# A change to a kernel

A Trainium2 kernel in Tile. Each change is traced through the code before it is run; then its result is given, and at the end why.

## The inputs

From the reference program:

~~~python
kernel_name = 'mk_gnn_preln_d1_gnn_r8_07dfc9'
def setup_inputs(seed: int=0):
    np.random.seed(seed)
    _w = jnp.asarray
    def _rec_inputs():
        import jax
        import jax.numpy as jnp
        _gk = jax.random.key(seed)
        x = -8.776e-05 + 1 * jax.random.normal(jax.random.fold_in(_gk, 1), (2500, 256), jnp.float32)
        src = jax.random.randint(jax.random.fold_in(_gk, 2), (80000,), 0, 2500, jnp.int32)
        dst = jax.random.randint(jax.random.fold_in(_gk, 3), (80000,), 0, 2500, jnp.int32)
        _o = jnp.argsort(dst, stable=True)
        src = src[_o]
        dst = dst[_o]
        return (x, src, dst)
    x, src, dst = _rec_inputs()
    def _L0_gnn_setup():
        import jax, jax.numpy as jnp
        import numpy as np
        N = 2500
        E = 40000
        DIN = 256
        DOUT = 256
        L = 3
        def _edge_conv(x, src, dst, W, b):
            xi = x[dst]
            xj = x[src]
            m = jnp.concatenate([xi, xj - xi], axis=-1) @ W + b
            s = jax.ops.segment_sum(m, dst, num_segments=N)
            cnt = jax.ops.segment_sum(jnp.ones((dst.shape[0],), m.dtype), dst, num_segments=N)
            return s / jnp.maximum(cnt, 1.0)[:, None]
        key = jax.random.key(seed)
        ks = jax.random.split(key, 4 + 2 * L)
        x = jax.random.normal(ks[0], (N, DIN), dtype=jnp.float32)
        edge_index = jax.random.randint(ks[1], (2, E), 0, N, dtype=jnp.int64)
        scale = 0.05
        inp = {'x': x, 'edge_index': edge_index}
        din = DIN
        for l in range(L):
            inp[f'W{l}'] = jax.random.normal(ks[2 + l], (2 * din, DOUT), dtype=jnp.float32) * scale
            inp[f'b{l}'] = jnp.zeros((DOUT,), dtype=jnp.float32)
            din = DOUT
        cat_dim = DIN + L * DOUT
        inp['Wf'] = jax.random.normal(ks[2 + L], (cat_dim, DOUT), dtype=jnp.float32) * scale
        inp['bf'] = jnp.zeros((DOUT,), dtype=jnp.float32)
        return inp
    _L0_gnn_all = _L0_gnn_setup()
    _L0_gnn_in = {k: v for k, v in _L0_gnn_all.items() if k in ('W0', 'b0', 'W1', 'b1', 'W2', 'b2', 'Wf', 'bf')}
    del _L0_gnn_all
    return {'x': x, 'src': src, 'dst': dst, 'L0_gnn_W0': _L0_gnn_in['W0'], 'L0_gnn_b0': _L0_gnn_in['b0'], 'L0_gnn_W1': _L0_gnn_in['W1'], 'L0_gnn_b1': _L0_gnn_in['b1'], 'L0_gnn_W2': _L0_gnn_in['W2'], 'L0_gnn_b2': _L0_gnn_in['b2'], 'L0_gnn_Wf': _L0_gnn_in['Wf'], 'L0_gnn_bf': _L0_gnn_in['bf']}
~~~

## The kernel

This version passes the check below. Parts that the changes do not touch are left out, as marked.

~~~python
from contextlib import ExitStack
import concourse.bass as bass
import concourse.tile as tile
from concourse import mybir
from concourse.masks import make_identity
from concourse._compat import with_exitstack
F32 = mybir.dt.float32
I32 = mybir.dt.int32
AF = mybir.ActivationFunctionType
OP = mybir.AluOpType
PSUM = bass.MemoryType.PSUM
DRAM = bass.MemoryType.DRAM
@with_exitstack
def general(ctx: ExitStack, tc: tile.TileContext, x, src, dst, Ws, bs, Wf, bf, out):
    nc = tc.nc
    P = 128
    N, D = x.shape
    E = src.shape[0]
    NT = (N + P - 1) // P
    NP = NT * P
    LAST = N - (NT - 1) * P
    L = len(Ws)
    DC = D // P
# ... lines 24 to 26 left out
    EB = J * P
    G = 512
    NG = NP // G
    TG = G // P
# ... lines 31 to 33 left out
    assert E == NCH * P and NCH == NB * J and NP % G == 0 and NT % KL == 0 and EB < BIG
    assert CELLS + EB < 2 ** 24
    const = ctx.enter_context(tc.tile_pool(name="const", bufs=1))
    dram = ctx.enter_context(tc.tile_pool(name="dram", bufs=1, space=DRAM))
    ps_big = ctx.enter_context(tc.tile_pool(name="ps_big", bufs=2, space=PSUM))
    ps_one = ctx.enter_context(tc.tile_pool(name="ps_one", bufs=1, space=PSUM))
    ps_mix = ctx.enter_context(tc.tile_pool(name="ps_mix", bufs=2, space=PSUM))
    work = ctx.enter_context(tc.tile_pool(name="work", bufs=2))
    at = dram.tile([CELLS + EB, 1], F32, name="at")
    build = ctx.enter_context(ExitStack())
    bpool = build.enter_context(tc.tile_pool(name="build", bufs=1))
    bwork = build.enter_context(tc.tile_pool(name="bwork", bufs=3))
    src_i = bpool.tile([P, NCH], I32, name="src_i")
    dst_i = bpool.tile([P, NCH], I32, name="dst_i")
# ... lines 48 to 56 left out
    ident = const.tile([P, P], F32, name="ident")
    make_identity(nc, ident)
    ones = const.tile([P, 1], F32, name="ones")
    nc.vector.memset(ones, 1.0)
    acc = const.tile([P, NT, D], F32, name="acc")
    nc.vector.memset(acc[:, NT - 1, :], 0.0)
    xr = x[0:(NT - 1) * P, :].rearrange("(k p) d -> p k d", p=P)
    for a in range(0, NT - 1, KL):
        b = min(a + KL, NT - 1)
        nc.scalar.dma_start(acc[:, a:b, :], xr[:, a:b, :])
    nc.scalar.dma_start(acc[:LAST, NT - 1, :], x[(NT - 1) * P:N, :])
    def row_of(v, name):
        t = const.tile([P, D], F32, name=name)
        nc.scalar.dma_start(t, bass.AP(tensor=v.tensor, offset=v.offset, ap=[[0, P], [1, D]]))
        return t
    wf_sb = const.tile([P, (L + 1) * DC, D], F32, name="wf_sb")
    nc.scalar.dma_start(wf_sb, Wf.rearrange("(c p) d -> p c d", p=P))
    bf_sb = row_of(bf, "bf_sb")
    w_sb, b_sb = [], []
    for l in range(L):
        w = const.tile([P, 2 * DC, D], F32, name=f"w{l}")
        nc.scalar.dma_start(w, Ws[l].rearrange("(c p) d -> p c d", p=P))
        w_sb.append(w)
        b_sb.append(row_of(bs[l], f"b{l}"))
    order = bpool.tile([P, EB], I32, name="order")
    nc.gpsimd.iota(order, pattern=[[1, EB]], base=0, channel_multiplier=-1)
    spare_i = bpool.tile([P, J], I32, name="spare_i")
    nc.gpsimd.iota(spare_i, pattern=[[P, J]], base=CELLS, channel_multiplier=1)
# ... lines 85 to 87 left out
    for j in range(J):
        nc.vector.tensor_scalar(weight[:, j, :], order, float(j * P), BIG, op0=OP.is_lt, op1=OP.mult)
        nc.vector.tensor_scalar(weight[:, j, :], weight[:, j, :], 1.0, None, op0=OP.add)
    key = bpool.tile([P, NCH], F32, name="key")
    nc.vector.scalar_tensor_tensor(key, src_i, float(NP), dst_i, op0=OP.mult, op1=OP.add)
    past = bpool.tile([P, NB, J], F32, name="past")
    for j in range(J):
        nc.vector.tensor_scalar(past[:, :, j], key.rearrange("p (b j) -> p b j", j=J)[:, :, j],
                                spare[:, j:j + 1], None, op0=OP.subtract)
# ... lines 97 to 102 left out
    def count_block(b):
        row = ps_big.tile([P, 2, G], F32, name="big").rearrange("p a n -> p (a n)")
        for j in range(J):
            c = b * J + j
            nc.tensor.transpose(row[:, j * P:(j + 1) * P], key[:, c:c + 1].to_broadcast([P, P]), ident)
        found = bwork.tile([P, J], F32, name="found")
        for j in range(J):
            c = b * J + j
            junk = bwork.tile([P, EB], F32, name="junk", bufs=1)
            nc.vector.scalar_tensor_tensor(junk, row[:, :EB], key[:, c:c + 1], weight[:, j, :],
                                           op0=OP.is_equal, op1=OP.mult, accum_out=found[:, j:j + 1])
        cell = bwork.tile([P, J], F32, name="cell")
        nc.vector.scalar_tensor_tensor(cell, found, BIG, past[:, b, :], op0=OP.is_lt, op1=OP.mult)
        cell_i = bwork.tile([P, J], I32, name="cell_i")
        nc.vector.tensor_add(cell_i, cell, spare)
        adds = []
        for j in range(J):
            d = nc.gpsimd.indirect_dma_start(
                out=at[:, :], out_offset=bass.IndirectOffsetOnAxis(ap=cell_i[:, j:j + 1], axis=0),
                in_=found[:, j:j + 1], in_offset=None, compute_op=OP.add)
# ... lines 123 to 125 left out
            adds.append(d)
        latest[:] = adds
    h = [const.tile([P, NT, D], F32, name=f"h{i}") for i in range(2)]
    hT = const.tile([P, DC, NP], F32, name="hT")
    def take(l, t):
        ht = h[l % 2][:, t, :]
        pt = ps_one.tile([P, DC, P], F32, name="pt")
        for c in range(DC):
            nc.tensor.transpose(pt[:, c, :], ht[:, c * P:(c + 1) * P], ident)
        nc.scalar.copy(hT[:, :, t * P:(t + 1) * P], pt)
        pf = ps_one.tile([P, D], F32, name="pf")
        for c in range(DC):
            nc.tensor.matmul(pf, hT[:, c, t * P:(t + 1) * P], wf_sb[:, l * DC + c, :],
                             start=(c == 0), stop=(c == DC - 1))
        nc.vector.tensor_add(acc[:, t, :], acc[:, t, :], pf)
        if l == L:
            n = P if t < NT - 1 else LAST
            nc.scalar.dma_start(out[t * P:t * P + n, :], acc[:n, t, :])
    def normalize(t):
        stats = work.tile([P, 6], F32, name="stats")
        nc.vector.bn_stats(stats, acc[:, t, :])
        mv = work.tile([P, 2], F32, name="mv")
        nc.vector.bn_aggr(mv, stats)
        rs = work.tile([P, 1], F32, name="rs")
        nc.vector.tensor_scalar(rs, mv[:, 1:2], 1e-5, None, op0=OP.add)
        nc.scalar.activation(rs, rs, AF.Sqrt)
        nc.vector.reciprocal(rs, rs)
        n = work.tile([P, D], F32, name="n")
        nc.vector.tensor_scalar(n, acc[:, t, :], mv[:, 0:1], rs, op0=OP.subtract, op1=OP.mult)
        nc.scalar.activation(h[0][:, t, :], n, AF.Relu)
        nc.vector.tensor_add(acc[:, t, :], acc[:, t, :], bf_sb)
    wd = [const.tile([P, DC, D], F32, name=f"wd{l}") for l in range(L)]
    for b in range(NB):
        count_block(b)
        if b == 0:
            for l in range(L):
                nc.vector.tensor_sub(wd[l], w_sb[l][:, :DC, :], w_sb[l][:, DC:, :])
        if b < NT:
            normalize(b)
            take(0, b)
    build.close()
    counts = at[0:CELLS, :].rearrange("(k p n) o -> p k (n o)", p=P, n=NP)
    stream = ctx.enter_context(tc.tile_pool(name="stream", bufs=4))
    some = const.tile([P, NT], F32, name="some")
    share = const.tile([P, NT], F32, name="share")
    def group(l, g):
        hl, hn = h[l % 2], h[(l + 1) % 2]
        pa = ps_big.tile([P, 2, G], F32, name="big")
        if l == 0:
            total = work.tile([P, G], F32, name="total")
        for q in range(0, NT, KL):
            a = stream.tile([P, KL, G], F32, name="a")
            behind(nc.sync.dma_start(a, counts[:, q:q + KL, g * G:(g + 1) * G]))
            for k in range(q, q + KL):
                for c in range(DC):
                    nc.tensor.matmul(pa[:, c, :], hl[:, k, c * P:(c + 1) * P], a[:, k - q, :],
                                     start=(k == 0), stop=(k == NT - 1))
                if l == 0:
                    if k == 0:
                        nc.vector.tensor_copy(total, a[:, 0, :])
                    else:
                        nc.vector.tensor_add(total, total, a[:, k - q, :])
        agg = work.tile([P, DC, G], F32, name="agg")
        nc.vector.tensor_copy(agg[:, 0, :], pa[:, 0, :])
        nc.scalar.copy(agg[:, 1, :], pa[:, 1, :])
        if l == 0:
            pc = ps_one.tile([P, D], F32, name="pf")
            for s in range(TG):
                nc.tensor.matmul(pc[:, s:s + 1], total[:, s * P:(s + 1) * P], ones, start=True, stop=True)
            ts = slice(g * TG, (g + 1) * TG)
            nc.vector.tensor_scalar(some[:, ts], pc[:, :TG], 1.0, None, op0=OP.min)
            nc.vector.tensor_scalar(share[:, ts], pc[:, :TG], 1.0, None, op0=OP.max)
            nc.vector.reciprocal(share[:, ts], share[:, ts])
        for s in range(TG):
            t = g * TG + s
            pm = ps_mix.tile([P, 2, D], F32, name="pm")
            for c in range(DC):
                nc.tensor.matmul(pm[:, 0, :], hT[:, c, t * P:(t + 1) * P], wd[l][:, c, :],
                                 start=(c == 0), stop=(c == DC - 1))
            for c in range(DC):
                nc.tensor.matmul(pm[:, 1, :], agg[:, c, s * P:(s + 1) * P], w_sb[l][:, DC + c, :],
                                 start=(c == 0), stop=(c == DC - 1))
            m = work.tile([P, D], F32, name="m")
            nc.vector.tensor_add(m, pm[:, 0, :], b_sb[l])
            nc.vector.scalar_tensor_tensor(m, pm[:, 1, :], share[:, t:t + 1], m, op0=OP.mult, op1=OP.add)
            nc.scalar.activation(hn[:, t, :], m, AF.Relu, scale=some[:, t:t + 1])
            take(l + 1, t)
    for l in range(L):
        for g in range(NG):
# ... lines 215 to 220 stand in the diff
        pass
def weave(one, n_one, two, n_two):
    i = j = 0
    while one is not None or two is not None:
        if two is None or (one is not None and i * n_two <= j * n_one):
            if next(one, DONE) is DONE:
                one = None
            i += 1
        else:
            if next(two, DONE) is DONE:
                two = None
            j += 1
def chain(*its):
    for it in its:
        yield from it
@with_exitstack
# ... lines 237 to 242 stand in the diff
    NT = (N + P - 1) // P
    NP = NT * P
    LAST = N - (NT - 1) * P
    L = len(Ws)
    DC = D // P
    R = E // P
    W = 6
    CH = 2
    S = 8
    CAP = CH * P
    NW = (N + W - 1) // W
    NV = NW * W
# ... lines 255 to 263 stand in the diff
    assert E == P * R and NV <= NP and BW * NB <= 512 and G <= 512 and CAP <= 256
    assert E + P < 2 ** 24 and NV - (NT - 1) * P <= PAD < P and D == DC * P
    const = ctx.enter_context(tc.tile_pool(name="const", bufs=1))
    dram = ctx.enter_context(tc.tile_pool(name="wdram", bufs=1, space=DRAM))
    ps_agg = ctx.enter_context(tc.tile_pool(name="ps_agg", bufs=2, space=PSUM))
    ps = ctx.enter_context(tc.tile_pool(name="ps", bufs=4, space=PSUM))
    wpool = ctx.enter_context(tc.tile_pool(name="wpool", bufs=2))
    hot = ctx.enter_context(tc.tile_pool(name="hot", bufs=2))
    def bank():
        return ps.tile([P, 512], F32, name="bank")
    def two_banks():
        return ps_agg.tile([P, DC, 512], F32, name="pa")
    acc = const.tile([P, NT, D], F32, name="acc")
    hT = const.tile([P, DC, NP], F32, name="hT")
    zh = const.tile([P, NT, D], F32R, name="zh")
    zl = const.tile([P, NT, D], F32R, name="zl")
    key_m = const.tile([P, NW, CH, 4], BF16, name="key_m")
    key_n = const.tile([P, NW, CH, 4], BF16, name="key_n")
    away = const.tile([P, WG, CAP], BF16, name="away")
    cnt = const.tile([P, NV], BF16, name="cnt")
    share = const.tile([P, NT], F32, name="share")
    brow = const.tile([P, L, D], F32, name="brow")
    bf_sb = const.tile([P, D], F32, name="bf_sb")
    ident = const.tile([P, P], F32, name="ident")
    ones = const.tile([P, 1], F32, name="ones")
# ... lines 289 to 300 stand in the diff
    SP.dma_start(first_i, dst.rearrange("(p c) -> p c", p=P)[:, 0:1])
    DVE.memset(acc[:, NT - 1, :], 0.0)
    xr = x[0:(NT - 1) * P, :].rearrange("(k p) d -> p k d", p=P)
    def load_x(queue, a, b):
# ... lines 305 to 327 stand in the diff
    lim_i = pp.tile([P, WG], I32, name="lim_i")
    POOL.iota(lim_i, pattern=[[P * W, WG]], base=0, channel_multiplier=W)
# ... lines 330 to 342 stand in the diff
    blk = pp.tile([P, WG], F32, name="blk")
    blk_i = pp.tile([P, WG], I32, name="blk_i")
    base = pp.tile([P, WG], F32, name="base")
    start_f = pp.tile([P, WG], F32, name="start_f")
    start_i = pp.tile([P, WG], I32, name="start_i")
    first = pp.tile([P, 1], F32, name="first")
    dst_rows = dst.rearrange("(p c) -> p c", p=P)
    src_e = src.rearrange("(e o) -> e o", o=1)
    dst_e = dst.rearrange("(e o) -> e o", o=1)
# ... lines 352 to 399 stand in the diff
        pt = bank()
        for q, k in enumerate((km, kn)):
            for j in range(CH):
                PE.transpose(pt[:, q * CAP + j * P:q * CAP + (j + 1) * P], k[:, j * P:(j + 1) * P], ident)
        for q, to in enumerate((key_m, key_n)):
            ACT.copy(to[:, i * P:i * P + n, :, :].rearrange("p n j r -> p j n r"),
                     pt[:, q * CAP:(q + 1) * CAP].rearrange("p (j n) -> p j n", j=CH)[:, :, :n]
# ... lines 407 to 419 stand in the diff
        part = deg_dram[i * PW:min((i + 1) * PW, NV)]
        ACT.dma_start(cnt[:, i * PW:min((i + 1) * PW, NV)],
                     bass.AP(tensor=part.tensor, offset=part.offset, ap=[[0, P], [1, min(PW, NV - i * PW)]]))
        yield
    def shares():
        cnt_n = hot.tile([P, NT], BF16, name="cnt_n")
        ACT.dma_start(cnt_n, deg_dram[0:NP].rearrange("(t p) -> p t", p=P))
        found = hot.tile([P, 1], F32, name="found")
        DVE.reduce_sum(found, deg.rearrange("p i c -> p (i c)"), axis=mybir.AxisListType.X)
        pf = bank()
        PE.matmul(pf[0:1, 0:1], found, ones, start=True, stop=True)
        DVE.tensor_scalar(missing, pf[0:1, 0:1], float(E), None, op0=OP.not_equal)
        yield
        some = hot.tile([P, NT], F32, name="some")
        DVE.tensor_scalar(share, cnt_n, 1.0, None, op0=OP.max)
        DVE.reciprocal(share, share)
        DVE.tensor_scalar(some, cnt_n, 1.0, None, op0=OP.min)
        DVE.tensor_mul(share, share, some)
        yield
    mv = pp.tile([P, NT, 2], F32, name="mv")
    rs = pp.tile([P, NT], F32, name="rs")
    off = pp.tile([P, NT], F32, name="off")
    def stats(b):
# ... lines 443 to 463 stand in the diff
                 pt[:, :, :D].rearrange("p i (c n) -> p i c n", c=DC))
    def nodes_split(l, t):
        pz = bank()
        for c in range(DC):
            PE.matmul(pz[:, :D], hT[:, c, t * P:(t + 1) * P], ws[l][1][:, c, :],
                      start=(c == 0), stop=(c == DC - 1))
        sc = share[:, t:t + 1]
        if t == NT - 1:
            zf = hot.tile([P, D], F32, name="zf")
            if l:
                DVE.scalar_tensor_tensor(zf, pz[:, :D], sc, brow[:, l, :], op0=OP.mult, op1=OP.add)
            else:
                DVE.tensor_add(zf, pz[:, :D], brow[:, l, :])
            ACT.copy(zh[:, t, :], zf)
            DVE.tensor_sub(zl[:, t, :], zf, zh[:, t, :].bitcast(F32))
        elif l:
# ... lines 480 to 508 stand in the diff
            one_m = hot.tile([P, BW * CH, P], BF16, name="one_m")
            one_n = hot.tile([P, BW * CH, NB], BF16, name="one_n")
            k = nb * CH
            for one, iota, keys_, m in ((one_m, iota_m, key_m, P), (one_n, iota_n, key_n, NB)):
                DVE.tensor_tensor(
                    one[:, :k, :].rearrange("p k (m r) -> p k m r", r=4),
                    iota.rearrange("p (m r) -> p m r", r=4).unsqueeze(1).to_broadcast([P, k, m // 4, 4]),
                    keys_[:, ws_, :, :].rearrange("p w j r -> p (w j) r").unsqueeze(2).to_broadcast([P, k, m // 4, 4]),
                    op=OP.is_equal)
            pb = bank()
            for w in range(nb):
                for j in range(CH):
                    PE.matmul(pb[:, w * NB:(w + 1) * NB], one_m[:, w * CH + j, :], one_n[:, w * CH + j, :],
                              start=(j == 0), stop=(j == CH - 1))
            ACT.copy(
                a[:, :, s * W:(s + nb) * W].rearrange("p t (w c) -> p t w c", c=W),
                pb[:, :nb * NB].rearrange("p (w t c) -> p t w c", w=nb, c=W))
            yield
        POOL.tensor_copy(a[PAD:PAD + 1, NT - 1, :n], cnt[PAD:PAD + 1, c0:c0 + n])
        SP.dma_start(a_dram[g][:, :, :n], a[:, :, :n].bitcast(F32))
        yield
    def load_a(g):
        a = new_a(g)
        n = group_of(g)[1]
        SP.dma_start(a[:, :, :n].bitcast(F32), a_dram[g][:, :, :n])
        return a
# ... lines 535 to 555 stand in the diff
    stats(0)
    next(find)
    scales(0)
# ... lines 559 to 642 stand in the diff
                del tiles[g]
                tiles[groups[j + 2]] = load_a(groups[j + 2])
    for t in range(NT):
        final(L, t)
def gnn_kernel(tc: tile.TileContext, x, src, dst, Ws, bs, Wf, bf, out):
    nc = tc.nc
    with tc.tile_pool(name="flag", bufs=1) as flag:
        missing = flag.tile([1, 1], I32, name="missing")
        by_windows(tc, x, src, dst, Ws, bs, Wf, bf, out, missing)
        again = nc.values_load(missing, min_val=0, max_val=1)
        with tc.If(again > 0):
            general(tc, x, src, dst, Ws, bs, Wf, bf, out)
_LAYERS = 3
_INS = ["x", "src", "dst"] + [f"L0_gnn_{n}{l}" for l in range(_LAYERS) for n in "Wb"] + ["L0_gnn_Wf", "L0_gnn_bf"]
def kernel(**inputs):
    import numpy as _np
    import concourse.bacc as _bacc
    import concourse.tile as _tile
    from concourse import mybir as _mybir
    from concourse.bass_utils import run_bass_kernel_spmd as _run
    nc = _bacc.Bacc("TRN2", target_bir_lowering=False, num_devices=1)
    arrays, aps = {}, {}
    for name in _INS:
        a = _np.ascontiguousarray(inputs[name])
        arrays[f"in_{name}_dram"] = a
        aps[name] = nc.dram_tensor(f"in_{name}_dram", a.shape, _mybir.dt.from_np(a.dtype), kind="ExternalInput").ap()
    shape = tuple(inputs["x"].shape)
    out = nc.dram_tensor("out_0_dram", shape, _mybir.dt.float32, kind="ExternalOutput").ap()
    with _tile.TileContext(nc) as tc:
        gnn_kernel(tc, aps["x"], aps["src"], aps["dst"],
                   [aps[f"L0_gnn_W{l}"] for l in range(_LAYERS)], [aps[f"L0_gnn_b{l}"] for l in range(_LAYERS)],
                   aps["L0_gnn_Wf"], aps["L0_gnn_bf"], out)
    r = _run(nc, [arrays], core_ids=[0])
    return r.results[0]["out_0_dram"]
~~~

## The check

Each version is built for the chip and then run in the instruction-level simulator with its race detector on. The run must end, and the outputs must be finite and agree with the reference within bounds. A version can fail by a data race, a semaphore race, a deadlock, NaN or inf, wrong values, a read of memory that it has not written, or a refusal by the build. The simulator fills memory that was never written with NaN and refuses most reads of bytes that still belong to an earlier tile. Tile gives a tile its slot at its first write; tiles of one tag take their slots in the order in which the code first writes them, while other ready work may be reordered; a deadlock over slots is found when the kernel is built.

## Change 1, to the kernel above

~~~diff
--- before.py
+++ after.py
@@ -215,6 +215,14 @@
             group(l, g)
 F32R = mybir.dt.float32r
 BF16 = mybir.dt.bfloat16
+class InOrder:
+    def __init__(self, tc, engine):
+        self.tc, self.engine = tc, engine
+    def __getattr__(self, name):
+        call = getattr(self.engine, name)
+        def ordered(*args, **kwargs):
+            return self.tc.keep_in_program_order(call(*args, **kwargs))
+        return ordered
 DONE = object()
 def run(it):
     for _ in it:
@@ -237,6 +245,7 @@
 def by_windows(ctx: ExitStack, tc: tile.TileContext, x, src, dst, Ws, bs, Wf, bf, out, missing):
     nc = tc.nc
     PE, DVE, ACT, POOL, SP = nc.tensor, nc.vector, nc.scalar, nc.gpsimd, nc.sync
+    DVEo = InOrder(tc, DVE)
     P = 128
     N, D = x.shape
     E = src.shape[0]
@@ -255,9 +264,11 @@
     WG = (NW + P - 1) // P
     NB = NT * W
     BW = 4
-    GW = 84
-    G = GW * W
-    NG = (NV + G - 1) // G
+    GWS = [42]
+    while sum(GWS) < NW:
+        GWS.append(min(84, NW - sum(GWS)))
+    G = max(GWS) * W
+    NG = len(GWS)
     FAR = 1024.0
     PAD = 96
     assert NP * FAR < 2 ** 24 and W <= S and NT * S <= 256
@@ -289,12 +300,15 @@
     iota_m = const.tile([P, P], BF16, name="iota_m")
     iota_n = const.tile([P, NB], BF16, name="iota_n")
     deg = const.tile([P, WG, W], F32, name="deg")
+    gsum = const.tile([P, WG, W + 2], F32, name="gsum")
+    nc_ = const.tile([P, W + 2], F32, name="nc_")
     deg_b = const.tile([P, WG, W], BF16, name="deg_b")
     lim = const.tile([P, WG], F32, name="lim")
     a_dram = [dram.tile([P, NT, G], F32, name=f"a_dram{g}") for g in range(NG)]
     deg_dram = dram.tile([WG * P * W], BF16, name="deg_dram")
-    apools = [ctx.enter_context(tc.tile_pool(name="apool0", bufs=1))]
+    apools = [None, ctx.enter_context(tc.tile_pool(name="apool1", bufs=1))]
     pre = ctx.enter_context(ExitStack())
+    apool_s = pre.enter_context(tc.tile_pool(name="apool_s", bufs=1))
     pp = pre.enter_context(tc.tile_pool(name="pre", bufs=1))
     pw = pre.enter_context(tc.tile_pool(name="prework", bufs=2))
     first_i = pp.tile([P, 1], I32, name="first_i")
@@ -305,23 +319,24 @@
         queue.dma_start(acc[:, a:min(b, NT - 1), :], xr[:, a:min(b, NT - 1), :])
         if b == NT:
             queue.dma_start(acc[:LAST, NT - 1, :], x[(NT - 1) * P:N, :])
-    batches = [(0, 2), (2, 6), (6, 12), (12, NT)]
-    load_x(ACT, *batches[0])
-    load_x(SP, *batches[1])
-    load_x(ACT, *batches[2])
+    batches = [(0, 2), (2, 6), (6, 8), (8, 14), (14, NT)]
+    chunks = [(0, 2), (2, 6), (6, 12), (12, NT)]
+    load_x(ACT, *chunks[0])
+    load_x(SP, *chunks[1])
+    load_x(ACT, *chunks[2])
     ws = [None] * L
     wfs = [None] * (L + 1)
-    def load_w(l):
-        wt = wpool.tile([P, DC, D], F32, name="wt")
-        wb = wpool.tile([P, DC, D], F32, name="wb")
-        SP.dma_start(wb, Ws[l][D:2 * D, :].rearrange("(c p) d -> p c d", p=P))
-        SP.dma_start(wt, Ws[l][0:D, :].rearrange("(c p) d -> p c d", p=P))
-        ws[l] = wt, wb
+    def load_wb(l):
+        ws[l] = wpool.tile([P, DC, D], F32, name="wt"), wpool.tile([P, DC, D], F32, name="wb")
+        SP.dma_start(ws[l][1], Ws[l][D:2 * D, :].rearrange("(c p) d -> p c d", p=P))
+    def load_wt(l):
+        SP.dma_start(ws[l][0], Ws[l][0:D, :].rearrange("(c p) d -> p c d", p=P))
     def load_wf(l):
         wfs[l] = wpool.tile([P, DC, D], F32, name="wf")
         SP.dma_start(wfs[l], Wf[l * D:(l + 1) * D, :].rearrange("(c p) d -> p c d", p=P))
-    load_w(0)
-    load_x(SP, *batches[3])
+    load_wb(0)
+    load_x(SP, *chunks[3])
+    load_wt(0)
     load_wf(0)
     SP.dma_start(bf_sb, bass.AP(tensor=bf.tensor, offset=bf.offset, ap=[[0, P], [1, D]]))
     make_identity(nc, ident)
@@ -330,13 +345,17 @@
     im_i = pp.tile([P, NT * S], I32, name="im_i")
     POOL.iota(im_i, pattern=[[1, NT * S]], base=0, channel_multiplier=0)
     POOL.memset(brow, 0.0)
-    POOL.memset(deg, 0.0)
+    nc_i = pp.tile([P, W + 2], I32, name="nc_i")
+    POOL.iota(nc_i, pattern=[[-1, W + 2]], base=1, channel_multiplier=0)
     for l in range(L):
         SP.dma_start(brow[PAD:PAD + 1, l, :], bs[l].rearrange("(o d) -> o d", o=1))
-    load_w(1)
-    load_wf(1)
+    for l in (1,):
+        load_wb(l)
+        load_wt(l)
+        load_wf(l)
     DVE.memset(ones, 1.0)
-    DVE.tensor_copy(lim, lim_i)
+    DVEo.tensor_copy(lim, lim_i)
+    DVEo.tensor_copy(nc_, nc_i)
     warm = pp.tile([P, 1], F32, name="warm")
     ACT.activation(warm, ones, AF.Sqrt)
     below = pp.tile([P, WG], F32, name="below")
@@ -352,48 +371,52 @@
     rows, edges = [None] * WG, [None] * WG
     def search_rows():
         row = bank()
-        DVE.tensor_copy(first, first_i)
+        DVEo.tensor_copy(first, first_i)
         PE.matmul(row[:, :P], first.to_broadcast([P, P]), ident, start=True, stop=True)
         yield
         for i in range(WG):
             junk = pw.tile([P, P], BF16, name="junk0")
-            DVE.tensor_scalar(junk, row[:, :P], lim[:, i:i + 1], None, op0=OP.is_lt, op1=OP.add,
+            DVEo.tensor_scalar(junk, row[:, :P], lim[:, i:i + 1], None, op0=OP.is_lt, op1=OP.add,
                               accum_out=below[:, i:i + 1])
-        DVE.tensor_scalar(blk, below, -1.0, 0.0, op0=OP.add, op1=OP.max)
-        DVE.tensor_copy(blk_i, blk)
-        for i in range(WG):
-            rows[i] = pp.tile([P, R], I32, name=f"rows{i}")
-            POOL.indirect_dma_start(
-                out=rows[i], out_offset=None, in_=dst_rows,
-                in_offset=bass.IndirectOffsetOnAxis(ap=blk_i[:, i:i + 1], axis=0))
-        yield
-    def search(i):
-        junk = pw.tile([P, R], BF16, name="junk1")
+        DVEo.tensor_scalar(blk, below, -1.0, 0.0, op0=OP.add, op1=OP.max)
+        DVEo.tensor_copy(blk_i, blk)
+        for i in range(2):
+            get_rows(i)
+        yield
+    def get_rows(i):
+        rows[i] = pw.tile([P, R], I32, name="rows")
+        POOL.indirect_dma_start(
+            out=rows[i], out_offset=None, in_=dst_rows,
+            in_offset=bass.IndirectOffsetOnAxis(ap=blk_i[:, i:i + 1], axis=0))
+    def search(i, DVE=DVE):
+        junk = pp.tile([P, R], BF16, name="junk1")
         DVE.tensor_scalar(junk, rows[i], lim[:, i:i + 1], None, op0=OP.is_lt, op1=OP.add,
                           accum_out=base[:, i:i + 1])
         DVE.scalar_tensor_tensor(start_f[:, i:i + 1], blk[:, i:i + 1], float(R), base[:, i:i + 1],
                                  op0=OP.mult, op1=OP.add)
         DVE.tensor_scalar(start_i[:, i:i + 1], start_f[:, i:i + 1], float(E - CAP), None, op0=OP.min)
-        es = pp.tile([P, CAP], I32, name=f"es{i}")
-        ed = pp.tile([P, CAP], I32, name=f"ed{i}")
+        es = pw.tile([P, CAP], I32, name="es")
+        ed = pw.tile([P, CAP], I32, name="ed")
         for t, of in ((ed, dst_e), (es, src_e)):
             POOL.indirect_dma_start(
                 out=t, out_offset=None, in_=of,
                 in_offset=bass.IndirectOffsetOnAxis(ap=start_i[:, i:i + 1], axis=0))
         edges[i] = es, ed
+        if i + 2 < WG:
+            get_rows(i + 2)
     def keys(i):
         n = min(P, NW - i * P)
         es, ed = edges[i]
         DVE.tensor_scalar(away[:, i, :], ed, lim[:, i:i + 1], None, op0=OP.subtract)
-        lo_i = pw.tile([P, CAP], I32, name="lo_i")
+        lo_i = pp.tile([P, CAP], I32, name="lo_i")
         DVE.tensor_scalar(lo_i, es, P - 1, None, op0=OP.bitwise_and)
-        km = pw.tile([P, CAP], F32, name="km")
+        km = pp.tile([P, CAP], F32, name="km")
         ACT.copy(km, lo_i)
-        hi_i = pw.tile([P, CAP], I32, name="hi_i")
+        hi_i = pp.tile([P, CAP], I32, name="hi_i")
         DVE.tensor_scalar(hi_i, es, ~(P - 1), 4, op0=OP.bitwise_and, op1=OP.logical_shift_right)
-        near = pw.tile([P, CAP], F32, name="near")
+        near = pp.tile([P, CAP], F32, name="near")
         DVE.tensor_scalar(near, away[:, i, :], 0.0, float(W - 1), op0=OP.max, op1=OP.min)
-        kn = pw.tile([P, CAP], F32, name="kn")
+        kn = pp.tile([P, CAP], F32, name="kn")
         DVE.scalar_tensor_tensor(kn, near, FAR, hi_i, op0=OP.mult, op1=OP.add)
         DVE.scalar_tensor_tensor(kn, away[:, i, :], 1.0 - FAR, kn, op0=OP.mult, op1=OP.add)
         yield
@@ -407,13 +430,13 @@
                      .unsqueeze(3).to_broadcast([P, CH, n, 4]))
         yield
     def degrees(i):
-        n = min(P, NW - i * P)
-        for c in range(W):
+        for q in range(W + 2):
             junk = hot.tile([P, CAP], BF16, name="junk2")
-            DVE.tensor_scalar(junk[:n], away[:n, i, :], float(c), None, op0=OP.is_equal, op1=OP.add,
-                              accum_out=deg[:n, i, c:c + 1])
-            if c % 2:
+            ACT.activation(junk, away[:, i, :], AF.Relu, bias=nc_[:, q:q + 1], accum_out=gsum[:, i, q:q + 1])
+            if q % 2:
                 yield
+        DVE.scalar_tensor_tensor(deg[:, i, :], gsum[:, i, 1:W + 1], -2.0, gsum[:, i, 0:W], op0=OP.mult, op1=OP.add)
+        DVE.tensor_add(deg[:, i, :], deg[:, i, :], gsum[:, i, 2:W + 2])
         DVE.tensor_copy(deg_b[:, i, :], deg[:, i, :])
         PW = P * W
         ACT.dma_start(deg_dram[i * PW:(i + 1) * PW].rearrange("(p c) -> p c", c=W), deg_b[:, i, :])
@@ -443,21 +466,20 @@
         t0, t1 = batches[b]
         for t in range(t0, t1):
             st = pw.tile([P, 6], F32, name="st")
-            DVE.bn_stats(st, acc[:, t, :])
-            DVE.bn_aggr(mv[:, t, :], st)
-        DVE.tensor_scalar(rs[:, t0:t1], mv[:, t0:t1, 1], 1e-5, None, op0=OP.add)
+            DVEo.bn_stats(st, acc[:, t, :])
+            DVEo.bn_aggr(mv[:, t, :], st)
+        DVEo.tensor_scalar(rs[:, t0:t1], mv[:, t0:t1, 1], 1e-5, None, op0=OP.add)
         ACT.activation(rs[:, t0:t1], rs[:, t0:t1], AF.Sqrt)
     def scales(b):
         t0, t1 = batches[b]
-        DVE.reciprocal(rs[:, t0:t1], rs[:, t0:t1])
-        DVE.scalar_tensor_tensor(off[:, t0:t1], mv[:, t0:t1, 0], -1.0, rs[:, t0:t1], op0=OP.mult, op1=OP.mult)
+        DVEo.reciprocal(rs[:, t0:t1], rs[:, t0:t1])
+        DVEo.scalar_tensor_tensor(off[:, t0:t1], mv[:, t0:t1, 0], -1.0, rs[:, t0:t1], op0=OP.mult, op1=OP.mult)
     def turn(q):
         pt = two_banks()
         for i in range(2):
             t = 2 * q + i
             h0 = pw.tile([P, D], F32, name="h0")
             ACT.activation(h0, acc[:, t, :], AF.Relu, bias=off[:, t:t + 1], scale=rs[:, t:t + 1])
-            POOL.tensor_add(acc[:, t, :], acc[:, t, :], bf_sb)
             for c in range(DC):
                 PE.transpose(pt[:, i, c * P:(c + 1) * P], h0[:, c * P:(c + 1) * P], ident)
         ACT.copy(hT[:, :, 2 * q * P:(2 * q + 2) * P].rearrange("p c (i n) -> p i c n", i=2),
@@ -480,29 +502,41 @@
             ACT.activation(zh[:, t, :], pz[:, :D], AF.Copy, scale=sc)
             DVE.scalar_tensor_tensor(zl[:, t, :], pz[:, :D], sc, zh[:, t, :].bitcast(F32),
                                      op0=OP.mult, op1=OP.subtract)
-        else:
-            ACT.copy(zh[:, t, :], pz[:, :D])
-            DVE.tensor_sub(zl[:, t, :], pz[:, :D], zh[:, t, :].bitcast(F32))
+    def first_split(t, n):
+        pz = bank()
+        for i in range(n):
+            for c in range(DC):
+                PE.matmul(pz[:, i * D:(i + 1) * D], hT[:, c, (t + i) * P:(t + i + 1) * P], ws[0][1][:, c, :],
+                          start=(c == 0), stop=(c == DC - 1))
+        ACT.copy(zh[:, t:t + n, :], pz[:, :n * D].rearrange("p (i d) -> p i d", i=n))
+        DVE.tensor_sub(zl[:, t:t + n, :], pz[:, :n * D].rearrange("p (i d) -> p i d", i=n),
+                       zh[:, t:t + n, :].bitcast(F32))
+    def first_final(t, n):
+        po = bank()
+        for i in range(n):
+            for c in range(DC):
+                PE.matmul(po[:, i * D:(i + 1) * D], hT[:, c, (t + i) * P:(t + i + 1) * P], wfs[0][:, c, :],
+                          start=(c == 0), stop=(c == DC - 1))
+        DVE.tensor_add(acc[:, t:t + n, :], acc[:, t:t + n, :], po[:, :n * D].rearrange("p (i d) -> p i d", i=n))
     def final(l, t):
         po = bank()
         for c in range(DC):
             PE.matmul(po[:, :D], hT[:, c, t * P:(t + 1) * P], wfs[l][:, c, :],
                       start=(c == 0), stop=(c == DC - 1))
-        if l:
-            DVE.scalar_tensor_tensor(acc[:, t, :], po[:, :D], share[:, t:t + 1], acc[:, t, :],
-                                     op0=OP.mult, op1=OP.add)
-        else:
-            DVE.tensor_add(acc[:, t, :], acc[:, t, :], po[:, :D])
+        DVE.scalar_tensor_tensor(acc[:, t, :], po[:, :D], share[:, t:t + 1], acc[:, t, :], op0=OP.mult, op1=OP.add)
         if l == L:
             n = P if t < NT - 1 else LAST
             SP.dma_start(out[t * P:t * P + n, :], acc[:n, t, :])
     def group_of(g):
-        return g * G, min(G, NV - g * G)
+        return sum(GWS[:g]) * W, GWS[g] * W
+    def touched(g):
+        c0, n = group_of(g)
+        return [t for t in range(NT) if (t + 1) * P > c0 and t * P < c0 + n]
     def new_a(g):
         return apools[g % 2].tile([P, NT, G], F32R, name="a")
     def build(g, a):
         c0, n = group_of(g)
-        w0, nw = g * GW, n // W
+        w0, nw = sum(GWS[:g]), GWS[g]
         for s in range(0, nw, BW):
             nb = min(BW, nw - s)
             ws_ = slice(w0 + s, w0 + s + nb)
@@ -535,21 +569,23 @@
     def by_count(g):
         c0, n = group_of(g)
         for o in range(DC):
-            POOL.tensor_mul(hT[:, o, c0:c0 + n], hT[:, o, c0:c0 + n], cnt[:, c0:c0 + n])
-    def layer(l, g, a):
+            DVE.tensor_mul(hT[:, o, c0:c0 + n], hT[:, o, c0:c0 + n], cnt[:, c0:c0 + n])
+    def layer(l, g, a, between=()):
         c0, n = group_of(g)
         pa = two_banks()
-        for o in range(DC):
-            for c in range(DC):
-                PE.matmul(pa[:, o, :n], ws[l][0][:, c, o * P:(o + 1) * P], hT[:, c, c0:c0 + n],
-                          start=(c == 0), stop=False)
-            yield
         for k in range(NT):
             for o in range(DC):
                 for z in (zh, zl):
                     PE.matmul(pa[:, o, :n], z[:, k, o * P:(o + 1) * P], a[:, k, :n],
-                              start=False, stop=(k == NT - 1 and z is zl))
+                              start=(k == 0 and z is zh), stop=False)
             yield
+            if k == NT // 2:
+                yield from between
+        for o in range(DC):
+            for c in range(DC):
+                PE.matmul(pa[:, o, :n], ws[l][0][:, c, o * P:(o + 1) * P], hT[:, c, c0:c0 + n],
+                          start=False, stop=(c == DC - 1))
+        yield
         ACT.activation(hT[:, :, c0:c0 + n], pa[:, :, :n], AF.Relu)
     find = search_rows()
     next(find)
@@ -559,84 +595,95 @@
     stats(1)
     turn(0)
     scales(1)
-    search(0)
+    stats(2)
+    search(0, DVEo)
+    turn(1)
+    scales(2)
+    stats(3)
+    turn(2)
+    scales(3)
     DVE.tensor_copy(iota_m, im_i[:, :P])
     DVE.tensor_copy(iota_n.rearrange("p (t c) -> p t c", c=W), im_i.rearrange("p (t c) -> p t c", c=S)[:, :, :W])
-    DVE.tensor_sub(ws[0][0], ws[0][0], ws[0][1])
-    turn(1)
-    nodes_split(0, 0)
-    nodes_split(0, 1)
-    stats(2)
-    turn(2)
-    nodes_split(0, 2)
-    nodes_split(0, 3)
-    scales(2)
-    for i in range(1, WG):
-        search(i)
+    first_split(0, 2)
     turn(3)
-    nodes_split(0, 4)
-    nodes_split(0, 5)
-    keys0 = keys(0)
-    next(keys0)
-    stats(3)
+    first_split(2, 2)
+    run(keys(0))
+    stats(4)
+    scales(4)
     turn(4)
-    nodes_split(0, 6)
-    next(keys0)
-    scales(3)
-    nodes_split(0, 7)
+    first_split(4, 2)
     def rest_of_nodes():
         for q in range(5, NT // 2):
             turn(q)
             yield
-            for t in (2 * q - 2, 2 * q - 1):
-                nodes_split(0, t)
-                yield
-        for t in (NT - 2, NT - 1):
-            nodes_split(0, t)
+            first_split(2 * q - 4, 2)
             yield
-        for t in range(NT):
-            final(0, t)
+        first_split(NT - 4, 2)
+        yield
+        first_split(NT - 2, 1)
+        nodes_split(0, NT - 1)
+        yield
+    a = apool_s.tile([P, NT, GWS[0] * W], F32R, name="a_s")
+    weave(build(0, a), 11, rest_of_nodes(), 12)
+    DVE.tensor_sub(ws[0][0], ws[0][0], ws[0][1])
+    finished = set()
+    def outputs_and_counts(g):
+        ts = [t for t in touched(g) if t not in finished]
+        finished.update(ts)
+        while ts:
+            n = min(2, len(ts))
+            first_final(ts[0], n)
+            ts = ts[n:]
             yield
-    a = new_a(0)
-    weave(chain(degrees(0), keys(1), keys(2), keys(3), build(0, a)), 34, rest_of_nodes(), 37)
-    pre.close()
-    apools.append(ctx.enter_context(tc.tile_pool(name="apool1", bufs=1)))
-    by_count(0)
-    later = chain(*[degrees(i) for i in range(1, WG)], shares())
+        by_count(g)
+        yield
+    def more_edges():
+        for i in range(1, WG):
+            search(i)
+            yield
+            yield from keys(i)
+        yield from degrees(1)
+    held = None
     for g in range(NG):
+        between = outputs_and_counts(g)
         if g + 1 < NG:
+            if g == 1:
+                pre.close()
+                apools[0] = ctx.enter_context(tc.tile_pool(name="apool0", bufs=1))
             a1 = new_a(g + 1)
+            one = build(g + 1, a1)
             if g == 0:
-                DVE.tensor_sub(ws[1][0], ws[1][0], ws[1][1])
-                weave(chain(later, build(1, a1)), 33, layer(0, 0, a), 22)
+                weave(chain(degrees(0), one), 27, chain(layer(0, g, a, between)), 26)
+                run(more_edges())
+            elif g == 1:
+                weave(chain(degrees(2), degrees(3), shares(), one), 33, layer(0, g, a, between), 26)
             else:
-                weave(build(g + 1, a1), 22, layer(0, g, a), 22)
-            by_count(g + 1)
-            held = a
-            a = a1
+                weave(one, 22, layer(0, g, a, between), 26)
+            held, a = a, a1
         else:
-            run(layer(0, g, a))
+            run(layer(0, g, a, between))
+    DVE.tensor_sub(ws[1][0], ws[1][0], ws[1][1])
     tiles = {NG - 1: a, NG - 2: held}
     for l in range(1, L):
         groups = list(range(NG))
         if l % 2:
             groups.reverse()
         if l + 1 < L:
-            load_w(l + 1)
+            load_wb(l + 1)
+            load_wt(l + 1)
             DVE.tensor_sub(ws[l + 1][0], ws[l + 1][0], ws[l + 1][1])
         load_wf(l + 1)
-        g1 = groups[0]
-        c0, n = group_of(g1)
-        touched = [t for t in range(NT) if (t + 1) * P > c0 and t * P < c0 + n]
-        order = [t for t in range(NT) if t not in touched] + touched
-        for t in order:
+        last = touched(groups[0])
+        for t in [t for t in range(NT) if t not in last] + last:
             nodes_split(l, t)
-        done = set()
+        if l == 1:
+            for t in range(NT):
+                POOL.tensor_add(acc[:, t, :], acc[:, t, :], bf_sb)
+        finished.clear()
         for j, g in enumerate(groups):
-            c0, n = group_of(g)
-            for t in range(NT):
-                if (t + 1) * P > c0 and t * P < c0 + n and t not in done:
-                    done.add(t)
+            for t in touched(g):
+                if t not in finished:
+                    finished.add(t)
                     final(l, t)
             run(layer(l, g, tiles[g]))
             if j + 2 < NG:
~~~

### Trace

1. Hunks in order, with N=2500, NT=20, NP=2560, NW=417, NV=2502, WG=4, DC=2.
   - `InOrder`/`DVEo`: wraps some vector calls in `keep_in_program_order`.
   - `GWS`, `G`, `NG`: uneven window groups.
   - `gsum`, `nc_`: new const tiles. `apools=[None, apool1]`; `apool_s` sits inside `pre`.
   - `batches`/`chunks`: x loads and statistics are cut differently. `load_w` splits into `load_wb`, `load_wt`.
   - `nc_i` iota added; `POOL.memset(deg, 0.0)` removed.
   - `rows`, `es`, `ed` move to two slots in `pw`; `junk1`, `lo_i`, `km`, `hi_i`, `near`, `kn` move to one slot in `pp`.
   - `degrees`: ScalarE Relu sums into `gsum`, then a second difference into `deg`.
   - `turn` loses its `bf_sb` addition, which moves to l == 1.
   - `first_split`, `first_final`: two node tiles per bank.
   - `by_count` on VectorE; `layer` puts the `hT` term last and takes `between`.
   - Driver: `build(0, a)` is woven with `rest_of_nodes()`; `degrees(0)` comes in the g == 0 trip; `pre.close()` at g == 1.

2. Groups. `GWS` becomes 42, 84, 84, 84, 84, 39 (sum 417), so NG=6 and G=504. The column ranges start at 0, 252, 756, 1260, 1764 and 2268, and the last one ends at 2502. `a_s` is [128, 20, 252] and `build(0, a)` uses n=252. The index expressions stay inside it.

3. Is `deg` still defined without its memset? `nc_` holds 1, 0, -1, ..., -6. For integer away v, relu(v+1-c) - 2relu(v-c) + relu(v-c-1) is 1 at v=c and 0 elsewhere, which matches slices 0:6, 1:7 and 2:8 of `gsum`. All 128 partitions are now written. Windows past 416 have lim at least 2502 while dst is at most 2499, so v is at most -3 and every sum is 0. The bias is a [P,1] SBUF operand, and Relu with an accumulator is legal for ScalarE. The sums are small integers, exact in fp32. The memset is replaced by full writes.

4. Who reads `cnt`, and when? Its writer is in `degrees(i)`: `ACT.dma_start(cnt[:, i * PW:min((i + 1) * PW, NV)], ...)`, with PW=768. No other printed line writes `cnt`: the const allocation `cnt = const.tile([P, NV], BF16, name="cnt")` has no memset beside it, and the setup shown in the diff clears only `acc`'s last tile, `brow` and `ones`.

5. Readers of `cnt`: `by_count`, and the tail of `build`, which no hunk alters: `POOL.tensor_copy(a[PAD:PAD + 1, NT - 1, :n], cnt[PAD:PAD + 1, c0:c0 + n])`. For g=0 this reads partition 96, columns 0 to 251.

6. The order of the first build by hand. Old driver: `chain(degrees(0), keys(1), keys(2), keys(3), build(0, a))`, so the DMA into columns 0:768 was traced before the copy. New driver: `weave(build(0, a), 11, rest_of_nodes(), 12)`. `build(0)` has ceil(42/4)=11 trips (s=0, 4, ..., 40), each ending in a yield. The next resumption runs the copy from `cnt` and `SP.dma_start(a_dram[0]...)`. `weave` returns only when both generators are exhausted, so the copy is traced inside it.

7. Could `degrees(0)` have been consumed earlier? Before that weave the driver runs `find`, `stats`, `scales`, `turn`, `search(0, DVEo)`, `first_split` and `run(keys(0))`. `keys` writes `away`, `key_m` and `key_n`, not `cnt`. `rest_of_nodes` touches `hT`, `zh`, `zl`. The first `degrees(0)` is in `weave(chain(degrees(0), one), 27, ...)` in the g == 0 trip, later in program order. Dependencies follow program order, so the copy has no producer to wait for, and the later DMA only becomes a write after that read. Partition 96 of `cnt` is unwritten at the copy on every schedule. That is a read of never-written bytes.

8. Would the bytes matter? Row PAD of the last source tile multiplies the bias row in `zh[:, NT-1, :]`. The simulator fill is NaN, so `a[96, 19, 0:252]` would carry NaN into the group 0 matmuls and into `a_dram[0]`. A zero bias does not cancel NaN. The read itself comes first.

9. `by_count(0)`: `between` starts after k=10, about the eleventh layer step. `degrees(0)` takes five steps of the other side at a ratio of 27 to 26, so it ends before. Groups 0 and 1 need columns below 756, inside 0:768. `build(2)` needs up to 1259 and follows `degrees(1)` in `more_edges`; `build(3)` follows `degrees(2)` and `degrees(3)`. Only `build(0)` outruns its count.

10. Do first outputs read `hT` before scaling? Group 0 touches tiles 0 and 1, and `first_final(0, 2)` precedes `by_count(0)`. Tile 1's columns 252 to 255 are scaled by group 1, after that output. Each later group repeats this pattern.

11. Paired banks: two 256-column fp32 outputs fill one 2 KiB bank. The second start clears the bits of the first, but the first group is already complete; the Trainium skill's PSUM page says the clearing leaves data alone. In `layer`, the start flag falls on k=0 with z=zh, one per bank o, and the `hT` matmuls accumulate and stop. The sum is unchanged.

12. Coverage: turns 0 to 4 then 5 to 9; splits at 0, 2, 4, then 6 to 14, then 16, 18 and 19. Statistics (6,8) serve turn 3, and (8,14) serve turns 4 to 6. `rows` allocates index i+2 after `search(i)` has read index i, so two slots suffice.

13. `pre.close()` at g == 1: `layer(0, 0, a)` on `a_s` is fully traced, and `degrees(2)` and `degrees(3)` use const and `hot` tiles. At the end, tiles 5 and 4 lie in pools 1 and 0. No stale handle is read.

14. Weighing: the one fault found is certain, `build(0)` copying from `cnt` ahead of its only writer. NaN in the output would be a consequence, met later than the unwritten read. Expected: the version fails on that read.

Verdict before the run: it reads memory that it has not written, or goes out of bounds (chance of passing: 4 in 100).

### Result

The version read memory that it had not written, or went out of bounds.

~~~text
RuntimeError: Attempt to read data for sbuf tensor cnt_83 (id: 14) accessed memory that's uninitialized
~~~

## Trying a fix

Step 7 found this fault: `cnt_83` is `cnt`, whose partition 96, columns 0 to 251, `build(0, a)` copies before `degrees(0)` is traced. A repair must trace `degrees(0)` once, ahead of that copy; the first weave's chain does so and serves `by_count(0)` too.

~~~diff
--- before.py
+++ after.py
@@ -625,5 +625,5 @@
         yield
     a = apool_s.tile([P, NT, GWS[0] * W], F32R, name="a_s")
-    weave(build(0, a), 11, rest_of_nodes(), 12)
+    weave(chain(degrees(0), build(0, a)), 17, rest_of_nodes(), 12)
     DVE.tensor_sub(ws[0][0], ws[0][0], ws[0][1])
     finished = set()
@@ -654,5 +654,5 @@
             one = build(g + 1, a1)
             if g == 0:
-                weave(chain(degrees(0), one), 27, chain(layer(0, g, a, between)), 26)
+                weave(one, 22, layer(0, g, a, between), 26)
                 run(more_edges())
             elif g == 1:
~~~

`run(keys(0))` has already traced the writes of `away[:, 0, :]`, so `degrees(0)` can run first and its DMA fills columns 0 to 767 of `cnt`. The later copies for groups 0 and 1 then have a producer, and Tile orders them. No tile is added. The risk is a second fault hidden behind the first, in the ScalarE sums in `gsum`, the paired banks or the rotated `pw` tiles; the traced orders and ranges there hold, so a pass is likely. Chance of passing: 86 in 100.

The patched version passed the check.

The pass confirms that tracing `degrees(0)` ahead of the first build's copy is enough, and no second fault showed; the patched version was not run on a chip. The patch cures the fault, since the copied columns now have a producer. It gives up one part of the change: `degrees(0)` no longer overlaps group 0's layer but stands in the first weave. The 11 block trips need no `cnt`, so chaining it just before the copy would also do.

## Why change 1 failed

The deciding rule is that a read such as this copy's must have a writer earlier in program order, because Tile draws its dependencies from that order, and a copy may not read never-written bytes; the second half comes from the stated check. Before the change the lines were protected by one chain, `chain(degrees(0), keys(1), keys(2), keys(3), build(0, a))`, whose first member filled the columns that the last one copies.

A chip would feed leftover bytes into the matmuls and `a_dram[0]` as bias counts: wrong for nonzero biases, and for these zero biases harmful if a leftover is NaN or inf (not run).

The trace in hindsight. The forecast was right. Steps 6 and 7 decided it, and both hold. Step 4 words two things wrongly: `ones` is filled with 1.0 and not cleared, and the memset of `acc` stands in the printed kernel, not in the diff. Its claim of a single writer holds: `cnt` is local to `by_windows`, and every line of that function is printed. Step 8's order, the unwritten read before any NaN, is settled too. The closings in steps 9 to 13 agree with the pass of the patched version, in which that code is unchanged except that `degrees(0)` now ends before the g == 0 trip, so the timing in step 9 no longer matters there. They settle nothing about a chip.

To carry over. When a generator is moved ahead of another in a reordered driver, list every buffer it reads, after the final loop yield too, and check that the bytes read still have a writer traced earlier.
